# A change to a kernel

A Trainium2 kernel in Tile for eight cores. Each change is traced through the code before it is run; then its result is given, and at the end why.

## The inputs

From the reference program:

~~~python
kernel_name = 'mk_adaln_d1_jaxref_r4_8fd093'
~~~

The reference program's inputs, by name, type and shape, before any split over the cores:

~~~text
L0_attn_x: bfloat16 [4, 2048, 256]
L0_attn_Wq_down: bfloat16 [256, 1024]
L0_attn_Wk_down: bfloat16 [256, 1024]
L0_attn_Wv_down: bfloat16 [256, 1024]
L0_attn_Wq_up_c: bfloat16 [64, 8]
L0_attn_Wq_up_e: bfloat16 [64, 8]
L0_attn_Wk_up_c: bfloat16 [64, 8]
L0_attn_Wk_up_e: bfloat16 [64, 8]
L0_attn_Wv_up: bfloat16 [64, 16]
L0_attn_Wc: bfloat16 [256, 256]
L0_ffn_gate_w: bfloat16 [12, 256]
L0_ffn_expert_bias: bfloat16 [12]
L0_ffn_w1: bfloat16 [8, 512, 256]
L0_ffn_w2: bfloat16 [8, 256, 512]
L0_c: bfloat16 [4, 256]
L0_wmod: bfloat16 [256, 1536]
~~~

## The kernel

This version passes the check below. Parts that the changes do not touch are left out, as marked.

~~~python
import contextlib
import numpy as np
import ml_dtypes
import concourse.bass as bass
import concourse.tile as tile
from concourse import mybir
F32 = mybir.dt.float32
BF = mybir.dt.bfloat16
F16 = mybir.dt.float16
I32 = mybir.dt.int32
ACT = mybir.ActivationFunctionType
ALU = mybir.AluOpType
AX = mybir.AxisListType
PS = bass.MemoryType.PSUM
SHIFT = 45.0
DEN_MAX = 1e30
NSUB = 32
NP = "L0_attn_"
CH = [(0, 256), (256, 256), (512, 256), (768, 128), (896, 128)]
LAG = 6
DVE_BUDGET = [1200.0, 800.0, 750.0, 750.0, 750.0]
BUDGET = [1500.0, 750.0, 680.0, 680.0, 680.0]
GAP = "gap"
def input_shard_spec():
    e8 = ("core_a", "core_b", "hbm")
    return {
        "L0_attn_x": (("core_a", "core_b"), None, None),
        "L0_c": (("core_a", "core_b"), None),
        "L0_ffn_w1": (e8, None, None),
        "L0_ffn_w2": (e8, None, None),
    }
def _tables():
# ... lines 33 to 63 left out
    rep = lambda a: np.tile(a, (1, 4, 1)).astype(np.float16)
# ... lines 65 to 67 left out
def kernel(tc, ins, outs):
    nc = tc.nc
    out = outs[0]
    T = _tables()
    dram = {k: nc.inline_tensor(v, name="tab_" + k) for k, v in T.items()}
    par = nc.sync.snap(nc.sync.partition_id() % 2)
    PE, DVE, ACTE, POOL = nc.tensor, nc.vector, nc.scalar, nc.gpsimd
    def open_pools(st):
        e = st.enter_context
        return (e(tc.tile_pool(name="work", bufs=2)), e(tc.tile_pool(name="pt", bufs=8)),
                e(tc.tile_pool(name="aps", bufs=1, space=PS)), e(tc.tile_pool(name="mps", bufs=1, space=PS)))
    def open_s(st):
        return st.enter_context(tc.tile_pool(name="sps", bufs=2, space=PS))
    with contextlib.ExitStack() as es:
        es.enter_context(tc.manual_schedule())
        cp = es.enter_context(tc.tile_pool(name="const", bufs=1))
        es2 = contextlib.ExitStack()
        wp, pp, aps, mps = open_pools(es2)
        sps = None
        pend = []
        half = []
        tail = [False]
        rot = {"i": 0, "f": 0, "ffn": False}
        def bank(i, dt):
            return mps.tile([128, 512 if dt == F32 else 1024], dt, name=f"b{i}")
        def flush_pend():
            while pend:
                f, k = pend.pop(0)
                f(k)
        def mm_ps(dt=F32, hold=False):
            rot["i"] += 1
            i = rot["i"] % 3
            if rot.get(i) and pend:
                flush_pend()
            rot[i] = hold
            return bank(i, dt)
        def f1_ps():
            if tail[0]:
                return big_ps()
            return mm_ps(F32, True)
        def big_ps(dt=F32):
            if sps is None:
                return pps.tile([128, 512 if dt == F32 else 1024], dt, name="f")
            if not half:
                for t in (s_pair(), s_pair()):
                    half.append(t)
                half[:] = [t[:, k, :] for k in range(2) for t in half]
            half.append(half.pop(0))
            ps = half[-1]
            return ps if dt == F32 else ps.bitcast(dt)
        def s_pair():
            return sps.tile([128, 2, 512], F32, name="s")
        xin = ins[NP + "x"][0]
        xw = xin.rearrange("(w i two) c -> two i w c", two=2, i=64)
        X = cp.tile([128, 16, 256], BF, name="X")
        def load_x(a, b):
            nc.sync.dma_start(out=X[0:64, a:b, :], in_=xw[bass.ds(par, 1), :, a:b, :].squeeze(0))
            nc.sync.dma_start(out=X[64:128, a:b, :], in_=xw[bass.ds(1 - par, 1), :, a:b, :].squeeze(0))
        pro = contextlib.ExitStack()
        pps = pro.enter_context(tc.tile_pool(name="pps", bufs=4, space=PS))
        prp = pro.enter_context(tc.tile_pool(name="pro", bufs=1))
        load_x(0, 4)
        cT = cp.tile([128, 2], BF, name="cT")
        ACTE.dma_start(out=cT[:], in_=ins["L0_c"].rearrange("o (h p) -> p (o h)", p=128), allow_slow_non_contiguous=True)
        idb = cp.tile([128, 128], BF, name="idb")
        ACTE.dma_start(out=idb[:], in_=dram["idb"][:, :])
        wu = {}
        wd = {}
        wmod = cp.tile([128, 2, 1536], BF, name="wmod")
        wmv = ins["L0_wmod"].rearrange("(h p) l -> p h l", p=128)
        def load_wu(n, eng):
            d = 16 if n == "v_up" else 8
            wu[n] = prp.tile([128, d], BF, name="wu" + n)
            eng.dma_start(out=wu[n][0:64, :], in_=ins[f"{NP}W{n}"][:, :])
            eng.dma_start(out=wu[n][64:128, :], in_=ins[f"{NP}W{n}"][:, :])
        def load_wd(n):
            wd[n] = prp.tile([128, 2, 1024], BF, name="wd" + n)
            wv = ins[f"{NP}W{n}_down"].rearrange("(h p) l -> p h l", p=128)
            for a in ((0, 512) if n == "k" else (0,)):
                b = 512 if n == "k" else 1024
                nc.sync.dma_start(out=wd[n][:, :, a:a + b], in_=wv[:, :, a:a + b])
        load_wu("k_up_c", POOL)
        load_wu("k_up_e", POOL)
        load_wu("q_up_c", POOL)
        load_wu("q_up_e", POOL)
        load_wd("k")
        load_wd("q")
        nc.sync.dma_start(out=wmod[:, :, 0:512], in_=wmv[:, :, 0:512])
        idh = cp.tile([128, 128], F16, name="idh")
        nc.sync.dma_start(out=idh[:], in_=dram["idh"][:, :])
        tk = cp.tile([128, 2048], F16, name="tk")
        cq = cp.tile([128, 1024], F16, name="cq")
        sq = cp.tile([128, 1024], F16, name="sq")
        mask = cp.tile([128, 64], BF, name="mask")
        tri = cp.tile([128, NSUB], F32, name="tri")
        onec = cp.tile([128, 1], F32, name="onec")
        bsel = cp.tile([128, 4], F16, name="bsel")
        def load_tab(t, n, a, b):
            nc.sync.dma_start(out=t[:, a:b], in_=dram[n][bass.ds(par, 1), :, a:b].squeeze(0))
        nc.sync.dma_start(out=onec[:], in_=dram["onec"][:, :])
        nc.sync.dma_start(out=bsel[:], in_=dram["bsel"][:, :])
        load_tab(tk, "tk", 0, 512)
        load_tab(cq, "cq", 0, 256)
        load_tab(sq, "sq", 0, 256)
        load_wd("v")
        load_wu("v_up", nc.sync)
        nc.sync.dma_start(out=tri[:], in_=dram["tri"][:, :])
        load_tab(mask, "mask", 0, 64)
        load_x(4, 8)
        load_tab(tk, "tk", 512, 1024)
        load_tab(cq, "cq", 256, 512)
        load_tab(sq, "sq", 256, 512)
        w1n = cp.tile([128, 4, 256], BF, name="w1n")
        nc.sync.dma_start(out=w1n[:], in_=ins["L0_ffn_w1"][0].rearrange("(b p) c -> p b c", p=128))
        w2n = cp.tile([128, 2, 512], BF, name="w2n")
        nc.sync.dma_start(out=w2n[:], in_=ins["L0_ffn_w2"][0].rearrange("(b p) f -> p b f", p=128))
        nc.sync.dma_start(out=wmod[:, :, 512:1536], in_=wmv[:, :, 512:1536])
        load_x(8, 16)
        load_tab(tk, "tk", 1024, 2048)
        load_tab(cq, "cq", 512, 1024)
        load_tab(sq, "sq", 512, 1024)
        XO = cp.tile([128, 8, 256], BF, name="XO")
        nc.sync.dma_start(out=XO[:], in_=xin.rearrange("(j r two) c -> two r j c", two=2, r=128)[bass.ds(par, 1)].squeeze(0))
        wc = cp.tile([128, 2, 256], BF, name="wc")
        nc.sync.dma_start(out=wc[:], in_=ins[NP + "Wc"].rearrange("(h p) l -> p h l", p=128))
        gw = cp.tile([12, 256], BF, name="gw")
        nc.sync.dma_start(out=gw[:], in_=ins["L0_ffn_gate_w"][:, :])
        eb = cp.tile([128, 12], BF, name="eb")
        nc.sync.dma_start(out=eb[:], in_=ins["L0_ffn_expert_bias"][:].partition_broadcast(128))
        bd = {}
        spec = {"ka": (32, [(0, "k_up_c", 0), (8, "k_up_e", 0), (16, "k_up_e", 1)]),
                "qa": (32, [(0, "q_up_c", 0), (8, "q_up_e", 0), (16, "q_up_e", 0)]),
                "qb": (32, [(8, "q_up_e", 1), (16, "q_up_e", 1)]),
                "v": (16, [(0, "v_up", 0)])}
        for vn, (width, _) in spec.items():
            bd[vn] = prp.tile([128, 2 * width], F16, name="bd" + vn)
            POOL.memset(bd[vn][:], 0.0)
        def bd_fill(vn):
            width, parts = spec[vn]
            for hh in range(2):
                sl = slice(64 * hh, 64 * hh + 64)
                for (off, src, rot) in parts:
                    s = wu[src]
                    o = bd[vn][sl, hh * width + off:hh * width + off + s.shape[1]]
                    if not rot:
                        POOL.tensor_copy(out=o, in_=s[sl, :])
                    else:
                        ov = o.rearrange("p (i two) -> p i two", two=2)
                        sv = s[sl, :].rearrange("p (i two) -> p i two", two=2)
                        POOL.tensor_scalar(out=ov[:, :, 0], in0=sv[:, :, 1], scalar1=-1.0, scalar2=None, op0=ALU.mult)
                        POOL.tensor_copy(out=ov[:, :, 1], in_=sv[:, :, 0])
        for vn in ("ka", "qa", "qb"):
            bd_fill(vn)
        kblk = [cp.tile([128, 4 * NSUB], F16, name=f"kblk{g}") for g in range(4)]
        mzs = [cp.tile([128, 4, 128], F16, name=f"mz{i}") for i in range(2)]
        for m in mzs:
            POOL.memset(m[:], 0.0)
        bd_fill("v")
        zer = cp.tile([128, 272], BF, name="zer")
        POOL.memset(zer[:], 0.0)
        V = cp.tile([128, 16, 16, 17], BF, name="V")
        POOL.memset(V[:, :, :, 16:17], 1.0)
        th0 = wp.tile([128, 2], F32, name="th0")
        ACTE.activation(th0[:], cT[:], ACT.Tanh, scale=0.5)
        DVE.scalar_tensor_tensor(out=th0[:], in0=th0[:], scalar=1.0, in1=cT[:], op0=ALU.add, op1=ALU.mult)
        sc = cp.tile([128, 2], BF, name="sc")
        DVE.tensor_scalar(out=sc[:], in0=th0[:], scalar1=0.5, scalar2=None, op0=ALU.mult)
        modc = cp.tile([128, 4, 2], F32, name="modc")
        def mod_cols(ks, ms):
            ps = mm_ps()
            for k, m in zip(ks, ms):
                for h in range(2):
                    for kk in range(2):
                        PE.matmul(ps[:, 2 * k + h:2 * k + h + 1], wmod[:, kk, m * 256 + h * 128:m * 256 + h * 128 + 128], sc[:, kk:kk + 1], start=kk == 0, stop=kk == 1)
            k0 = ks[0]
            DVE.tensor_scalar(out=modc[:, k0, :], in0=ps[:, 2 * k0:2 * k0 + 2], scalar1=0.0, scalar2=None, op0=ALU.add)
            DVE.tensor_scalar(out=modc[:, k0 + 1, :], in0=ps[:, 2 * k0 + 2:2 * k0 + 4], scalar1=1.0, scalar2=None, op0=ALU.add)
        nhalf = cp.tile([128, 4], F32, name="nhalf")
        POOL.memset(nhalf[:], -0.5)
        def rsqrt(dst, src, n, eng=None):
            if eng is POOL:
                v = wp.tile([128, n], F32, name=f"rs_v{n}")
                POOL.tensor_scalar(out=v[:], in0=src, scalar1=1e-5, scalar2=None, op0=ALU.add)
                POOL.tensor_tensor(out=dst, in0=v[:], in1=nhalf[:, 0:n], op=ALU.pow)
                return
            v = wp.tile([128, n], F32, name=f"rs_v{n}")
            DVE.tensor_scalar(out=v[:], in0=src, scalar1=1e-5, scalar2=None, op0=ALU.add)
            y = wp.tile([128, n], I32, name=f"rs_y{n}")
            DVE.tensor_scalar(out=y[:], in0=v[:].bitcast(I32), scalar1=1, scalar2=None, op0=ALU.arith_shift_right)
            DVE.tensor_scalar(out=y[:], in0=y[:], scalar1=-1.0, scalar2=float(0x5F3759DF), op0=ALU.mult, op1=ALU.add)
            yf = y[:].bitcast(F32)
            t = wp.tile([128, n], F32, name=f"rs_t{n}")
            for it in range(2):
                o = dst if it == 1 else yf
                DVE.tensor_tensor(out=t[:], in0=yf, in1=yf, op=ALU.mult)
                DVE.scalar_tensor_tensor(out=t[:], in0=t[:], scalar=-0.5, in1=v[:], op0=ALU.mult, op1=ALU.mult)
                DVE.scalar_tensor_tensor(out=o, in0=t[:], scalar=1.5, in1=yf, op0=ALU.add, op1=ALU.mult)
        hT = cp.tile([128, 2, 16, 128], F16, name="hT")
        lnt = {}
        def ln_stats(a, b, eng=None):
            n = b - a
            st = wp.tile([128, n, 6], F32, name=f"st{n}")
            mv = wp.tile([128, n, 2], F32, name=f"mv{n}")
            for w in range(n):
                if w % 2 == 0:
                    yield (0, 680, "")
                DVE.bn_stats(out=st[:, w, :], in_=X[:, a + w, :])
            yield GAP
            for w in range(n):
                DVE.bn_aggr(out=mv[:, w, :], in_=st[:, w, :])
            rstd = wp.tile([128, n], F32, name=f"rstd{n}")
            rsqrt(rstd[:], mv[:, :, 1], n, eng or POOL)
            for w in range(n):
                lnt[a + w] = (mv[:, w, 0:1], rstd[:, w:w + 1])
            yield GAP
            yield GAP
        zt = {}
        def ln_z(i, eng=None):
            z = wp.tile([128, 256], F16, name="z", bufs=6)
            (eng or DVE).tensor_scalar(out=z[:], in0=X[:, i, :], scalar1=lnt[i][0], scalar2=lnt[i][1], op0=ALU.subtract, op1=ALU.mult)
            zt[i] = z
        def ln_t(a, ps):
            for w in range(4):
                for h in range(2):
                    PE.transpose(ps[:, h * 512 + w * 128:h * 512 + w * 128 + 128], zt[a + w][:, h * 128:h * 128 + 128], idh[:])
        def ln_h(a, h, ps, dve=False):
            if dve:
                DVE.tensor_scalar(out=hT[:, h, a:a + 4, :].rearrange("p a b -> p (a b)"), in0=ps[:, h * 512:h * 512 + 512], scalar1=modc[:, 1, h:h + 1], scalar2=modc[:, 0, h:h + 1], op0=ALU.mult, op1=ALU.add)
                return
            ACTE.activation(hT[:, h, a:a + 4, :].rearrange("p a b -> p (a b)"), ps[:, h * 512:h * 512 + 512], ACT.Identity, bias=modc[:, 0, h:h + 1], scale=modc[:, 1, h:h + 1])
        dT = {}
        def fold_t(n, eng_copy):
            dT[n] = prp.tile([128, 8, 256], F16, name="wdT" + n)
            for i in range(2):
                ps = big_ps(BF)
                for b in range(4):
                    for h in range(2):
                        PE.transpose(ps[:, b * 256 + h * 128:b * 256 + h * 128 + 128], wd[n][:, h, (4 * i + b) * 128:(4 * i + b) * 128 + 128], idb[:])
                eng_copy(out=dT[n][:, 4 * i:4 * i + 4, :].rearrange("p a b -> p (a b)"), in_=ps[:])
        weff = {}
        def fold_m(vn, n, eng_copy):
            width = spec[vn][0]
            weff[vn] = cp.tile([128, 2, 16 * width], F16, name="weff" + vn)
            for h in range(2):
                ps = big_ps()
                for b in range(8):
                    PE.matmul(ps[:, b * 2 * width:(b + 1) * 2 * width], dT[n][:, b, h * 128:h * 128 + 128], bd[vn][:], start=True, stop=True)
                eng_copy(out=weff[vn][:, h, :], in_=ps[:, 0:16 * width])
        act_copy = lambda out, in_: ACTE.copy(out, in_)
        dve_copy = lambda out, in_: DVE.tensor_copy(out=out, in_=in_)
        kT = [cp.tile([128, 16, 128], F16, name=f"kT{g}") for g in range(4)]
        qT = [cp.tile([128, 1024], F16, name=f"qT{g}") for g in range(4)]
        def k_proj(g, a, b):
            n = 128 * (b - a)
            ps = mm_ps()
            for h in range(2):
                PE.matmul(ps[:, 0:n], weff["ka"][:, h, g * 128:g * 128 + 128], hT[:, h, a:b, :], start=h == 0, stop=h == 1)
            DVE.scalar_tensor_tensor(out=kT[g][:, a:b, :].rearrange("p a b -> p (a b)"), in0=ps[:, 0:n], scalar=onec[:], in1=tk[:, 128 * a:128 * b], op0=ALU.add, op1=ALU.mult)
        def v_proj(w2):
            ps = mm_ps()
            for w in range(2):
                for h in range(2):
                    PE.matmul(ps[:, w * 256:w * 256 + 256], hT[:, h, 2 * w2 + w, :], weff["v"][:, h, :], start=h == 0, stop=h == 1)
            ACTE.copy(V[:, 2 * w2:2 * w2 + 2, :, 0:16], ps[:].rearrange("p (w h d) -> p w h d", w=2, h=16))
        def kblk_fill(g):
            POOL.tensor_tensor(out=kblk[g][:].rearrange("p (e k) -> p e k", e=4), in0=kT[g][:, 0, 0:NSUB].unsqueeze(1).to_broadcast([128, 4, NSUB]),
                               in1=bsel[:].unsqueeze(2).to_broadcast([128, 4, NSUB]), op=ALU.mult)
        mzi = [0]
        def q_steps(g, q0, w):
# ... lines 337 to 340 left out
            for h in range(2):
                PE.matmul(pa[:, 0:w], weff["qa"][:, h, g * 128:g * 128 + 128], hT[:, h, q0 // 64:(q0 + w) // 64, 0:64], start=h == 0, stop=h == 1)
            ta = wp.tile([128, 256], F16, name="ta")
            DVE.tensor_tensor(out=ta[:, 0:w], in0=pa[:, 0:w], in1=cq[:, cs], op=ALU.mult)
            yield (1.03 * w, 1.9 * w, "m")
            pb = mm_ps()
            for h in range(2):
                PE.matmul(pb[:, 0:w], weff["qb"][:, h, g * 128:g * 128 + 128], hT[:, h, q0 // 64:(q0 + w) // 64, 0:64], start=h == 0, stop=h == 1)
            tb = wp.tile([128, 256], F16, name="tb")
            DVE.tensor_tensor(out=tb[:, 0:w], in0=pb[:, 0:w], in1=sq[:, cs], op=ALU.mult)
            DVE.tensor_tensor(out=qT[g][:, cs], in0=ta[:, 0:w], in1=tb[:, 0:w], op=ALU.add)
            for _ in range(4):
                yield GAP
            yield (60 * nj, 300 + 180 * nj, "m")
            ps = mm_ps()
            for j in range(nj):
                PE.matmul(ps[:, j * 4 * NSUB:(j + 1) * 4 * NSUB], qT[g][:, q0 + 128 * j:q0 + 128 * j + 128], kblk[g][:], start=True, stop=True)
            mx = wp.tile([128, 4, 4], F32, name="mx")
            src = ps[:, 0:nj * 4 * NSUB].rearrange("p (j h k) -> p j h k", j=nj, h=4)
            if q0 == 0:
                tm = wp.tile([128, 4, NSUB], F32, name="tm")
                DVE.tensor_tensor(out=tm[:], in0=src[:, 0], in1=tri[:].unsqueeze(1).to_broadcast([128, 4, NSUB]), op=ALU.add)
                DVE.tensor_reduce(out=mx[:, 1:nj, :], in_=src[:, 1:nj], axis=AX.X, op=ALU.max)
                DVE.tensor_reduce(out=mx[:, 0, :], in_=tm[:], axis=AX.X, op=ALU.max)
            else:
                DVE.tensor_reduce(out=mx[:, 0:nj, :], in_=src, axis=AX.X, op=ALU.max)
            mz = mzs[mzi[0] % 2]
            mzi[0] += 1
            DVE.tensor_scalar(out=mz[:, 0:nj, :].rearrange("p j (h r) -> p j h r", r=32)[:, :, :, 24], in0=mx[:, 0:nj, :], scalar1=SHIFT, scalar2=-1.0, op0=ALU.add, op1=ALU.mult)
            for _ in range(4):
                yield GAP
            yield (60 * nj, 1.25 * w, "m")
            psr = mm_ps()
            for j in range(nj):
                PE.matmul(psr[:, j * 128:j * 128 + 128], mz[:, j, :], idh[:], start=True, stop=True)
            DVE.tensor_tensor(out=qT[g][:, cs], in0=qT[g][:, cs], in1=psr[:, 0:w], op=ALU.add)
        def prep(g, ka, kb, q0, w):
            for a in range(ka, kb, 4):
                b = min(a + 4, kb)
                yield (131 * (b - a), 165 * (b - a) + 0, "m")
                k_proj(g, a, b)
                if a == 0:
                    kblk_fill(g)
            yield from q_steps(g, q0, w)
        def drain(gen):
            for _ in gen:
                pass
        drain(ln_stats(0, 4, DVE))
        for i in range(4):
            ln_z(i)
        fold_t("k", act_copy)
        fold_t("q", act_copy)
        mod_cols((0, 1), (0, 1))
        pz = mm_ps(F16)
        ln_t(0, pz)
        fold_m("ka", "k", dve_copy)
        for h in range(2):
            ln_h(0, h, pz, True)
        fold_m("qa", "q", act_copy)
        fold_m("qb", "q", act_copy)
        first = [prep(g, 0, 4, 0, 256) for g in range(4)]
        def adv(g):
            r = GAP
            while r == GAP:
                r = next(first[g], None)
            while r is not None and r != GAP:
                r = next(first[g], None)
        adv(0)
        adv(1)
        fold_t("v", act_copy)
        adv(0)
        adv(0)
        adv(2)
        fold_m("v", "v", act_copy)
        adv(1)
        adv(1)
        for w2 in range(2):
            v_proj(w2)
        WO = cp.tile([128, 2048], BF, name="WO")
        WT = cp.tile([128, 8, 2048], BF, name="WT")
        w1T = WT[:, :, 0:1024].rearrange("p e (h f) -> p e h f", h=2)
        w2T = WT[:, :, 1024:2048].rearrange("p e (b d) -> p e b d", b=4)
        pro.close()
        sps = open_s(es2)
        def expert_t():
            yield (550, 0, "m")
            ps = mm_ps(BF)
            for h in range(2):
                for b in range(4):
                    PE.transpose(ps[:, h * 512 + b * 128:h * 512 + b * 128 + 128], w1n[:, b, h * 128:h * 128 + 128], idb[:])
            act_copy(WO[:, 0:1024], ps[:])
            yield GAP
            yield (550, 0, "m")
            ps = mm_ps(BF)
            for b in range(4):
                for h in range(2):
                    PE.transpose(ps[:, b * 256 + h * 128:b * 256 + h * 128 + 128], w2n[:, h, b * 128:b * 128 + 128], idb[:])
            act_copy(WO[:, 1024:2048], ps[:])
            for p in range(4):
# ... lines 440 to 447 left out
        scb = cp.tile([128, 2, 128], BF, name="scb")
# ... lines 449 to 451 left out
        def consts():
# ... lines 453 to 455 left out
            def gate_bc(m, nm):
                ps = mm_ps()
                for kk in range(2):
                    PE.matmul(ps[:, 0:256], scb[:, kk, :], wmod[:, kk, m * 256:m * 256 + 256], start=kk == 0, stop=kk == 1)
                v = wp.tile([128, 256], F32, name="gab", bufs=1)
                ACTE.copy(v[:], ps[:, 0:256])
                s = wp.tile([128, 256], F32, name="gsg", bufs=1)
                g = cp.tile([128, 256], F32, name=nm)
# ... lines 464 to 471 left out
            gbh = cp.tile([128, 256], BF, name="gbh")
            POOL.tensor_scalar(out=gbh[:], in0=cst["gb"][:], scalar1=0.5, scalar2=None, op0=ALU.mult)
            dg = cp.tile([128, 2, 256], F16, name="dg")
# ... lines 475 to 481 left out
            wcg = cp.tile([128, 2, 256], F16, name="wcg")
# ... lines 483 to 486 left out
            gwT = cp.tile([128, 2, 12], F16, name="gwT")
            ps = mm_ps(BF)
            for h in range(2):
                PE.transpose(ps[:, h * 16:h * 16 + 12], gw[:, h * 128:h * 128 + 128], idb[0:12, 0:12])
            DVE.tensor_copy(out=gwT[:], in_=ps[:, 0:32].rearrange("p (h d) -> p h d", h=2)[:, :, 0:12])
            cst["gwT"] = gwT
            cst["gbh"] = gbh
        def scale_w2():
            for e in range(8):
                POOL.tensor_tensor(out=w2T[:, e], in0=w2T[:, e], in1=cst["gbh"][:].unsqueeze(1).to_broadcast([128, 4, 256]), op=ALU.mult)
                yield GAP
                yield GAP
# ... lines 499 to 513 left out
        def v_late(a, b):
            for w2 in range(a // 2, b // 2):
                yield (530, 0, "m")
                v_proj(w2)
        y = cp.tile([128, 8, 256], F16, name="y")
# ... lines 519 to 535 left out
        units = []
        for c in range(len(CH)):
            bl = bins_of(c)
            for g in range(4):
                for bi in range(0, len(bl), 2):
                    two = bl[bi:bi + 2]
                    sup = dict(c=c, g=g, segs=[s for b in two for s in b])
                    for pr in range(2):
                        o = 0
                        for k, b in enumerate(two):
                            units.append(dict(c=c, g=g, segs=b, pr=pr, sup=sup if pr + k == 0 else None, of=sup, o=o, late=2 * pr + k >= 2 * len(two) - 2, first=bi + pr + k == 0, last=bi + k == len(bl) - 1 and pr == 1))
                            o += sum(s[2] for s in b)
        start = {}
        for i, u in enumerate(units):
            start.setdefault((u["c"], u["g"]), i)
        def emit_s(u):
            sup = u["sup"]
            if sup is None:
                return
            g = sup["g"]
            half.clear()
            ss = [s_pair() for _ in range(2)]
            o = 0
            for kb, q0, w in sup["segs"]:
                for e in range(4):
                    rw = slice(32 * e, 32 * e + 32)
                    PE.matmul(ss[e // 2][:, e % 2, o:o + w], kT[g][rw, kb, :], qT[g][rw, q0:q0 + w], start=True, stop=True, skip_group_check=True)
                o += w
            sup["P"] = []
            for s in ss:
                P = pp.tile([128, 2, 512], BF, name="P")
                ACTE.activation(P[:, :, 0:o], s[:, :, 0:o], ACT.Exp)
                sup["P"].append(P)
        def emit_mask(u):
            P = u["of"]["P"][u["pr"]]
            o = u["o"]
            for kb, q0, w in u["segs"]:
                if kb * 64 >= CH[u["c"]][0]:
                    DVE.tensor_tensor(out=P[:, :, o:o + 64], in0=P[:, :, o:o + 64], in1=mask[:].unsqueeze(1).to_broadcast([128, 2, 64]), op=ALU.min)
                o += w
        accs = {}
        rc = cp.tile([128, 8, 16, 1], F32, name="rc")
        def emit_pv(u):
            c, g = u["c"], u["g"]
            Q0, W = CH[c]
            nj = W // 128
            if u["first"]:
                acc = accs[0] = aps.tile([128, 4, 4, 17], F32, name="acc")
                n = nj * 68
                PE.matmul(acc[:].rearrange("p a b c -> p (a b c)")[:, 0:n], zer[:, 0:128], zer[:, 0:n], start=True, stop=False, skip_group_check=True)
            acc = accs[0]
            P = u["of"]["P"][u["pr"]]
            o = u["o"]
            for kb, q0, w in u["segs"]:
                q = q0 - Q0
                e0 = q + w
                while q < e0:
                    n = 128 - q % 128
                    for e in range(2):
                        hd = 2 * u["pr"] + e
                        oo = o + q - (q0 - Q0)
                        PE.matmul(acc[q % 128:q % 128 + n, q // 128, hd, :], P[:, e, oo:oo + n], V[:, kb, 4 * g + hd, :],
                                  start=False, stop=False, skip_group_check=True)
                    q += n
                o += w
            if u["last"]:
                r = rc[:, Q0 // 128:Q0 // 128 + nj, 4 * g:4 * g + 4]
                DVE.reciprocal(r, acc[:, 0:nj, :, 16:17])
                DVE.tensor_tensor(out=y[:, Q0 // 128:Q0 // 128 + nj, 64 * g:64 * g + 64].rearrange("p j (h d) -> p j h d", h=4), in0=acc[:, 0:nj, :, 0:16],
                                  in1=r.to_broadcast([128, nj, 4, 16]), op=ALU.mult)
        ff = {}
        def gaps(c):
            if c < len(CH) - 1:
                yield GAP
                yield GAP
        def pre(c):
            q0, w = CH[c]
            nj = w // 128
            J = q0 // 128
            rot["ffn"] = True
            x1 = fp.tile([128, 2, 256], F32, name="x1", bufs=2)[:, 0:nj]
            yT = fp.tile([128, 2, 256], F16, name="yT")[:, :, 0:w]
            yield (120 * nj, 300 * nj, "m")
            ps = mm_ps(F16)
            for j in range(nj):
                for h in range(2):
                    PE.transpose(ps[:, h * 512 + j * 128:h * 512 + j * 128 + 128], y[:, J + j, h * 128:h * 128 + 128], idh[:])
            DVE.tensor_copy(out=yT, in_=ps[:].rearrange("p (h n) -> p h n", h=2)[:, :, 0:w])
            yield from gaps(c)
            yield from gaps(c)
            st = fp.tile([128, 4, 6], F32, name="st2")
            mv = fp.tile([128, 4, 2], F32, name="mv2")
            n2 = min(2, nj)
            for j2 in range((nj + 1) // 2):
                if c == len(CH) - 1:
                    warm = mm_ps()
                    for _ in range(6):
                        PE.matmul(warm[:, 0:272], zer[:, 0:128], zer[:], start=True, stop=True)
                yield (270 * n2, 680 * n2, "m")
                ps = mm_ps()
                for jj in range(n2):
                    j = 2 * j2 + jj
                    for h in range(2):
                        PE.matmul(ps[:, jj * 256:jj * 256 + 256], yT[:, h, j * 128:j * 128 + 128], cst["wcg"][:, h, :], start=h == 0, stop=h == 1)
                DVE.tensor_tensor(out=x1[:, 2 * j2:2 * j2 + n2, :], in0=ps[:, 0:256 * n2].rearrange("p (a b) -> p a b", a=n2), in1=XO[:, J + 2 * j2:J + 2 * j2 + n2, :], op=ALU.add)
                for jj in range(n2):
                    DVE.bn_stats(out=st[:, 2 * j2 + jj, :], in_=x1[:, 2 * j2 + jj, :])
            yield from gaps(c)
            for j in range(nj):
                DVE.bn_aggr(out=mv[:, j, :], in_=st[:, j, :])
            rstd = fp.tile([128, 4], F32, name="rstd2")
            rsqrt(rstd[:, 0:nj], mv[:, 0:nj, 1], nj, POOL if c else DVE)
            yield from gaps(c)
            yield from gaps(c)
            z2 = fp.tile([128, 2, 256], F16, name="z2")
# ... lines 651 to 656 left out
            if c == len(CH) - 1:
                warm = mm_ps()
                for _ in range(14):
                    PE.matmul(warm[:, 0:272], zer[:, 0:128], zer[:], start=True, stop=True)
            h2T = fp.tile([128, 2, 256], F16, name="h2T", bufs=2)
            yield (120 * nj, 150 + 2.4 * w, "m")
            ps = mm_ps(F16)
            for j in range(nj):
                for h in range(2):
                    PE.transpose(ps[:, h * 512 + j * 128:h * 512 + j * 128 + 128], z2[:, j, h * 128:h * 128 + 128], idh[:])
            for h in range(2):
                DVE.tensor_scalar(out=h2T[:, h, 0:w], in0=ps[:, h * 512:h * 512 + w], scalar1=modc[:, 3, h:h + 1], scalar2=modc[:, 2, h:h + 1], op0=ALU.mult, op1=ALU.add)
            yield from gaps(c)
            yield from gaps(c)
            gt = fp.tile([128, 4, 12], F32, name="gt", bufs=2)[:, 0:nj]
            wz = fp.tile([128, 4], F32, name="wz", bufs=2)
            R = fp.tile([128, 2, 256], BF, name="R", bufs=2)[:, 0:nj]
# ... lines 674 to 676 left out
            for j in range(nj):
                for h in range(2):
                    PE.matmul(ps[:, j * 12:j * 12 + 12], h2T[:, h, j * 128:j * 128 + 128], cst["gwT"][:, h, :], start=h == 0, stop=h == 1)
            sh = [128, nj, 12]
            lg = fp.tile([128, 4, 12], F32, name="lg")[:, 0:nj]
            DVE.tensor_tensor(out=lg, in0=ps[:, 0:12 * nj].rearrange("p (a b) -> p a b", a=nj), in1=eb[:].unsqueeze(1).to_broadcast(sh), op=ALU.add)
            t8 = fp.tile([128, 4, 8], F32, name="t8")
            for j in range(nj):
                DVE.max(out=t8[:, j, :], in_=lg[:, j, :])
            gv = fp.tile([128, 4, 12], F32, name="gv")[:, 0:nj]
            mk = fp.tile([128, 4, 12], F32, name="mk")[:, 0:nj]
# ... lines 688 to 693 left out
            if c == len(CH) - 1:
                df = fp.tile([128, 1], F32, name="df")
# ... lines 696 to 707 left out
            sm = fp.tile([128, 4], F32, name="sm")[:, 0:nj]
# ... lines 709 to 713 left out
        def main(c):
            q0, w = CH[c]
            nj = w // 128
            J = q0 // 128
# ... lines 718 to 723 left out
            def second(e, j2):
                ps = mm_ps()
                for jj in range(n2):
                    j = n2 * j2 + jj
                    if e == 8:
                        for h in range(2):
                            PE.matmul(ps[:, jj * 256:jj * 256 + 256], h2T[:, h, j * 128:j * 128 + 128], cst["dg"][:, h, :], start=h == 0, stop=h == 1)
                    else:
                        for b in range(4):
                            PE.matmul(ps[:, jj * 256:jj * 256 + 256], hid[e][:, b, j * 128:j * 128 + 128], w2T[:, e, b, :], start=b == 0, stop=b == 3)
                for jj in range(n2):
                    j = n2 * j2 + jj
                    g = wz[:, j:j + 1] if e == 8 else gt[:, j, e:e + 1]
                    DVE.scalar_tensor_tensor(out=R[:, j, :] if e == 7 else x1[:, j, :], in0=ps[:, jj * 256:jj * 256 + 256], scalar=g, in1=x1[:, j, :], op0=ALU.mult, op1=ALU.add)
            def act_half(k):
                if k not in cur:
                    return
                e, b0, ps = cur.pop(k)
                if c == len(CH) - 1:
                    ACTE.activation(hid[e][:, b0:b0 + nb, :].rearrange("p b n -> p (b n)"), ps, ACT.Silu)
                    return
                t = fp.tile([128, 512], F16, name="tht", bufs=3)
                ACTE.activation(t[:], ps, ACT.Tanh, scale=0.5)
                DVE.scalar_tensor_tensor(out=hid[e][:, b0:b0 + nb, :].rearrange("p b n -> p (b n)"), in0=t[:], scalar=1.0, in1=ps, op0=ALU.add, op1=ALU.mult)
            todo = [(8, j2) for j2 in range(nj // n2)]
            for k, (e, b0) in enumerate(steps):
                if b0 == 0 and e >= 3:
                    while any(t[0] == 8 or t[0] <= e - 3 for t in todo):
                        if ff.get("gate", -1) < c:
# ... lines 753 to 758 left out
                if b0 == 0:
                    hid[e] = fp.tile([128, 1024], F16, name="hid", bufs=4)[:, 0:4 * w]
                    hid[e] = hid[e].rearrange("p (b n) -> p b n", b=4)
                ps = f1_ps()
                for b in range(nb):
                    for h in range(2):
                        PE.matmul(ps[:, b * w:b * w + w], w1T[:, e, h, (b0 + b) * 128:(b0 + b) * 128 + 128], h2T[:, h, 0:w], start=h == 0, stop=h == 1)
                cur[k] = (e, b0, ps[:, 0:512])
                pend.append((act_half, k))
                if tail[0] and k >= 1:
                    act_half(k - 1)
                if k >= 3 and steps[k - 3][1] + nb == 4:
                    todo += [(steps[k - 3][0], j2) for j2 in range(nj // n2)]
                if todo and k >= 2 and ff.get("gate", -1) >= c:
                    t = todo.pop(0)
                    yield (n2 * (526 if t[0] < 8 else 263), n2 * 330, "m")
# ... lines 775 to 786 left out
        def gather(c, R, J, a, n):
            every = gp.tile([128, 8, 512], BF, name="every")[:, :, 0:n * 256]
# ... lines 789 to 792 left out
            def flush():
                ov = out.rearrange("b (j r two) c -> two j r b c", two=2, r=128)
                ev = every.rearrange("p (b two) (j d) -> p two j b d", two=2, j=n)
                for j in range(n):
                    for t in range(2):
                        eng = nc.sync if (c < len(CH) - 1 or t == 0) else ACTE
                        eng.dma_start(out=ov[t, J + a + j], in_=ev[:, t, j])
            flushes.append((now[0] + 30, flush))
        gathers = []
        def poll(force=False):
            while flushes and (force or flushes[0][0] <= now[0]):
                flushes.pop(0)[1]()
                if gathers and not flushes:
                    gather(*gathers.pop(0))
            if gathers and not flushes:
                gather(*gathers.pop(0))
                if force:
                    poll(True)
        flushes = []
        now = [0]
        fpool = {}
        class Lazy:
            def __init__(self, n):
                self.n = n
            def tile(self, *a, **k):
                if self.n not in fpool:
                    fpool[self.n] = es2.enter_context(tc.tile_pool(name=self.n, bufs=1))
                return fpool[self.n].tile(*a, **k)
        fp, gp = Lazy("ffn"), Lazy("gat")
        def chain(*gens):
            for gn in gens:
                yield from gn
        S0 = start
        NU = len(units)
        at = lambda n: (lambda i: i >= n)
        D = 8
        done = set()
        aft = lambda n, *names: (lambda i: i >= n and all(x in done for x in names))
        even, odd = [], []
        for c, (q0, lead) in enumerate(((0, 99), (256, 24), (512, 32), (768, 32))):
            for g in range(4):
                if (c, g) in ((0, 0), (0, 1)):
                    continue
                gen = (lambda g=g: first[g]) if c == 0 else (lambda g=g, q0=q0: prep(g, q0 // 64, q0 // 64 + 4, q0, 256))
                (odd if g % 2 else even).append([gen, aft(S0[c, g] - lead, *([] if c == 0 else ["ln%d" % c])), S0[c, g] - (4 if c == 0 else D)])
        late = []
        for c in (1, 2, 3):
            w = 4 * c
            late.append([lambda w=w, c=c: chain(ln_late(w), mark("ln%d" % c)), aft(S0[c, 0] - (72 if c != 2 else 56)), S0[c, 0] - (12 if c == 1 else 30)])
            late.append([lambda w=w: v_late(w, w + 4), aft(S0[c, 0] - (8 if c == 1 else 30)), S0[c, 0]])
        misc = [
            [expert_t, aft(1), S0[1, 2]],
            [scale_w2, aft(0, "cst"), S0[3, 0]],
        ]
        misc2 = [[lambda: chain(consts(), mark("cst")), aft(12), S0[1, 2]]]
        def mark(n):
            done.add(n)
            yield GAP
        LAST = len(CH) - 1
        pres = [[(lambda c=c: pre(c)), aft(S0[c + 1, 0] + LAG + 2 if c < LAST else NU + LAG, "cst"), 10 ** 5] for c in range(LAST + 1)]
        mains = [[(lambda c=c: main(c)), (lambda i, c=c: ff.get("pre", -1) >= c), 10 ** 5] for c in range(LAST + 1)]
        streams = [late, even, odd, misc, misc2, mains, pres]
        used = [0]
        def peek(st, i):
            while st:
                j = st[0]
                if len(j) == 3:
                    if not j[1](i):
                        return None
                    j.append(j[0]())
                    j.append(next(j[3], None))
                if j[4] is not None:
                    return j[4]
                st.pop(0)
            return None
        def grant(st):
            j = st[0]
            j[4] = next(j[3], None)
        credit = dcredit = 0.0
        pvq = []
        for i in range(NU + LAG):
            now[0] = i
            flush_pend()
            if i < NU:
                for st_ in streams:
                    while st_ and st_[0][2] <= i:
                        if peek(st_, 10 ** 6) is not None:
                            grant(st_)
                emit_s(units[i])
            if 3 <= i <= NU + 2:
                emit_mask(units[i - 3])
            if i >= LAG:
                pvq.append(units[i - LAG])
            if pvq and not (len(pvq) <= 3 and pvq[0]["first"] and i > LAG and i < NU):
                while pvq:
                    emit_pv(pvq.pop(0))
            uu = units[min(i, NU - 1)]
            b = BUDGET[uu["c"]] * sum(t[2] for t in uu["segs"]) / 512
            credit = min(credit + b, 1000)
            dcredit = min(dcredit + DVE_BUDGET[uu["c"]], 1.5 * DVE_BUDGET[uu["c"]])
            m = 0
            tot = 0
            lim = 1 if rot["ffn"] else 2
            go = True
            blocked = set()
            while go:
                go = False
                for si, st_ in enumerate(streams):
                    if si in blocked or credit <= 0 or dcredit <= 0:
                        continue
                    r = peek(st_, i)
                    if r is None:
                        blocked.add(si)
                    elif r == GAP:
                        grant(st_)
                        blocked.add(si)
                    elif credit < 0.4 * r[0] or (r[2] == "m" and tot >= 2) or (r[2] == "f" and not uu["late"]):
                        continue
                    else:
                        if r[2] == "m":
                            m += 1
                            tot += 1
                        elif r[2] == "f":
                            m = 0
                        credit -= r[0]
                        dcredit -= r[1]
                        grant(st_)
                        go = True
            poll()
        flush_pend()
        tail[0] = True
        rmin = cp.tile([128, 1], F32, name="rmin")
        DVE.tensor_reduce(out=rmin[:], in_=rc[:].rearrange("p a b c -> p (a b c)"), axis=AX.X, op=ALU.min)
        unsafe = cp.tile([128, 2], BF, name="unsafe")
        DVE.tensor_scalar(out=unsafe[:], in0=rmin[:].to_broadcast([128, 2]), scalar1=DEN_MAX ** -1, scalar2=None, op0=ALU.is_lt)
        unsafe8 = cp.tile([128, 8, 2], BF, name="unsafe8")
        def spread():
            with tc.collective(replica_groups=[list(range(8))], shared_outs=[unsafe8[:]], sems=1) as cc:
                (recv,) = cc.sems
                inc = cc.remote_dma_broadcast_einops(unsafe8[:], unsafe[:], remote_sem=recv, repeat="R p f -> S p R f")
                cc.wait_inc(recv, inc, acquire=[unsafe8[:]])
        flag = cp.tile([1, 1], I32, name="flag")
        def flag_sum():
            ps = mm_ps()
            PE.matmul(ps[0:1, 0:16], V[:, 0, 0, 16:17], unsafe8[:].rearrange("p a b -> p (a b)"), start=True, stop=True)
            DVE.tensor_reduce(out=flag[:], in_=ps[0:1, 0:16], axis=AX.X, op=ALU.max)
        dum = wp.tile([128, 2], F32, name="th0")
        ACTE.activation(dum[:], cT[:], ACT.Silu)
        late_steps = 0
        while any(streams):
            now[0] += 1
            if ff.get("gate", -1) == LAST:
                late_steps += 1
                if late_steps == 2:
                    spread()
                if late_steps == 8:
                    flag_sum()
            for st_ in streams:
                for _ in range(2):
                    if peek(st_, 10 ** 4) is not None:
                        grant(st_)
            if ff.get("gate", -1) == LAST:
                poll()
        for k in range(late_steps + 1, 9):
            {2: spread, 8: flag_sum}.get(k, lambda: None)()
        poll(True)
        def redo():
            mq = fp.tile([128, 2, 256], F32, name="x1", bufs=2)
            for e in range(2):
                nc.sync.dma_start(out=mq[:, e, :], in_=dram["maskq"][bass.ds(par, 1)].squeeze(0))
            ms = fp.tile([128, 2, 256], F32, name="x1", bufs=2)
            for g in range(4):
                for j in range(8):
                    qb = fp.tile([128, 2, 256], F16, name="z2")[:].rearrange("p a (b n) -> p (a b) n", b=2)
                    POOL.tensor_tensor(out=qb, in0=qT[g][:, 128 * j:128 * j + 128].unsqueeze(1).to_broadcast([128, 4, 128]), in1=bsel[:].unsqueeze(2).to_broadcast([128, 4, 128]), op=ALU.mult)
                    pm = wp.tile([128, 4, NSUB], F32, name="tm")
                    for k in range(j + 1):
                        for e in range(0, 4, 2):
                            ps = mm_ps()
                            for i in range(2):
                                PE.matmul(ps[:, 256 * i:256 * i + 256], qb[:, e + i, :], kT[g][:, 2 * k:2 * k + 2, :], start=True, stop=True)
                            sv = ps[:].rearrange("p (a b) -> p a b", a=2)
                            if k == j:
# ... lines 976 to 978 left out
                    mx = wp.tile([128, 4, 4], F32, name="mx")
# ... lines 980 to 982 left out
                    psr = mm_ps()
                    PE.matmul(psr[:, 0:128], mz[:, 0, :], idh[:], start=True, stop=True)
                    cs = slice(128 * j, 128 * j + 128)
                    DVE.tensor_tensor(out=qT[g][:, cs], in0=qT[g][:, cs], in1=psr[:, 0:128], op=ALU.add)
# ... lines 987 to 1000 left out
        with tc.If(bad > 0):
            es2 = contextlib.ExitStack()
            wp, pp, aps, mps = open_pools(es2)
            sps = open_s(es2)
            redo()
            es2.close()
~~~

## The check

Each version is built for the chip and then run in the instruction-level simulator with its race detector on. The run must end, and the outputs must be finite and agree with the reference within bounds. A version can fail by a data race, a semaphore race, a deadlock, NaN or inf, wrong values, a read of memory that it has not written, or a refusal by the build. The simulator fills memory that was never written with NaN and refuses most reads of bytes that still belong to an earlier tile. Tile gives a tile its slot at its first write; tiles of one tag take their slots in the order in which the code first writes them, while other ready work may be reordered; a deadlock over slots is found when the kernel is built.

## Change 1, to the kernel above

~~~diff
--- before.py
+++ after.py
@@ -126,6 +126,8 @@
         pro = contextlib.ExitStack()
         pps = pro.enter_context(tc.tile_pool(name="pps", bufs=4, space=PS))
         prp = pro.enter_context(tc.tile_pool(name="pro", bufs=1))
+        zer = cp.tile([128, 272], BF, name="zer")
+        DVE.memset(zer[:], 0.0)
         load_x(0, 4)
         cT = cp.tile([128, 2], BF, name="cT")
         ACTE.dma_start(out=cT[:], in_=ins["L0_c"].rearrange("o (h p) -> p (o h)", p=128), allow_slow_non_contiguous=True)
@@ -223,8 +225,6 @@
         for m in mzs:
             POOL.memset(m[:], 0.0)
         bd_fill("v")
-        zer = cp.tile([128, 272], BF, name="zer")
-        POOL.memset(zer[:], 0.0)
         V = cp.tile([128, 16, 16, 17], BF, name="V")
         POOL.memset(V[:, :, :, 16:17], 1.0)
         th0 = wp.tile([128, 2], F32, name="th0")
@@ -385,6 +385,9 @@
         def drain(gen):
             for _ in gen:
                 pass
+        warm = big_ps()
+        for _ in range(20):
+            PE.matmul(warm[:, 0:272], zer[:, 0:128], zer[:], start=True, stop=True)
         drain(ln_stats(0, 4, DVE))
         for i in range(4):
             ln_z(i)
@@ -580,9 +583,11 @@
             Q0, W = CH[c]
             nj = W // 128
             if u["first"]:
-                acc = accs[0] = aps.tile([128, 4, 4, 17], F32, name="acc")
+                accs[2] = True
+                bank_ = accs[1] = aps.tile([128, 512], F32, name="acc")
+                acc = accs[0] = bank_[:, 0:272].rearrange("p (a b c) -> p a b c", a=4, b=4)
                 n = nj * 68
-                PE.matmul(acc[:].rearrange("p a b c -> p (a b c)")[:, 0:n], zer[:, 0:128], zer[:, 0:n], start=True, stop=False, skip_group_check=True)
+                PE.matmul(bank_[:, 0:n], zer[:, 0:128], zer[:, 0:n], start=True, stop=False, skip_group_check=True)
             acc = accs[0]
             P = u["of"]["P"][u["pr"]]
             o = u["o"]
@@ -599,6 +604,7 @@
                     q += n
                 o += w
             if u["last"]:
+                accs[2] = False
                 r = rc[:, Q0 // 128:Q0 // 128 + nj, 4 * g:4 * g + 4]
                 DVE.reciprocal(r, acc[:, 0:nj, :, 16:17])
                 DVE.tensor_tensor(out=y[:, Q0 // 128:Q0 // 128 + nj, 64 * g:64 * g + 64].rearrange("p j (h d) -> p j h d", h=4), in0=acc[:, 0:nj, :, 0:16],
@@ -919,6 +925,9 @@
                         grant(st_)
                         go = True
             poll()
+            if i >= LAG and i < S0[1, 1] and accs[2]:
+                for _ in range(4):
+                    PE.matmul(accs[1][:, 0:136], zer[:, 0:128], zer[:, 0:136], start=False, stop=False, skip_group_check=True)
         flush_pend()
         tail[0] = True
         rmin = cp.tile([128, 1], F32, name="rmin")
~~~

### Trace

1. The diff, hunk by hunk.
 - Hunk 1 creates `zer` ([128, 272] BF, pool `const`) right after `prp` opens and fills it with `DVE.memset`.
 - Hunk 2 removes the later `zer` tile and its `POOL.memset`.
 - Hunk 3 takes a tile from `big_ps()` and issues 20 matmuls of 272 columns into it, before `drain(ln_stats(0, 4, DVE))`.
 - Hunk 4 makes the accumulator a [128, 512] F32 tile `bank_`, still named "acc", with `acc` a view of its first 272 columns. It sets `accs[1]` and `accs[2]`.
 - Hunk 5 sets `accs[2] = False` at a group's last unit.
 - Hunk 6 adds, after `poll()`, four matmuls per trip into `accs[1][:, 0:136]` with `start=False`, for i from LAG up to `S0[1, 1]`.

2. `zer`. Who writes the bytes before the first read? `DVE.memset(zer[:], 0.0)` covers all 272 columns on 128 partitions. It precedes in code the hunk 3 matmuls, the accumulator openings in `emit_pv`, and the `warm` matmuls of `pre`. The write on VectorE and the reads on TensorE meet on a tracked tile, so Tile derives the wait. The name `zer` is bound once in `kernel`, and the removed block held no other instruction, only this tile and its memset. The pool still holds one 544-byte `zer` per partition, so the total does not grow. A bf16 memset to SBUF is ordinary VectorE work. Neighbours on DVE come later and touch other tiles; on POOL, the `mzs` memsets, `bd_fill("v")` and the `V` memset remain and do not use `zer`.

3. The warm-up in hunk 3. At this point `sps` is None, so `big_ps` takes `pps.tile([128, 512], F32, name="f")`, one 2 KiB bank. Bank count: `aps` 1, `mps` 3 (b0, b1, b2), `pps` 4, total 8. The request adds no slot, only one more use of tag "f".
 Does this extra use block a later one? The order of "f" tiles becomes: warm, two from `fold_t("k")`, two from `fold_t("q")`, and so on. The second tile of `fold_t("q")` is the fifth and takes the warm slot. Its release depends on the 20 matmuls, which need only `zer`. They stand earlier on the same PE queue and wait for nothing that comes after. Later "f" tiles are each evacuated by a copy before reuse, so no cycle forms.

4. Operands of hunk 3: stationary `zer[:, 0:128]`, moving `zer[:, 0:272]`, both bf16 in SBUF; output 272 fp32 = 1088 bytes in one bank. Each has `start=True, stop=True`, so nothing accumulates, and the tile is never read. The next owner of the slot, a transpose of `wd["q"]`, overwrites all 1024 bf16 columns before its copy reads them. `pps` closes at `pro.close()`, and the banks pass to `sps` under Tile's tracking. The name `warm` is an outer local here and a separate local inside `pre`.

5. The accumulator's shape. 512 × 4 = 2048 bytes is exactly the bank that the earlier 1088-byte tile was padded to. The view `bank_[:, 0:272].rearrange("p (a b c) -> p a b c", a=4, b=4)` gives c = 272/16 = 17, the old layout with the same strides. The opening matmul writes `bank_[:, 0:n]`, n = 68·nj: 136 for the 256-wide chunks, 68 for the 128-wide. Reads at the end are `acc[:, 0:nj, ...]`, whose highest column is 68·nj − 1, so columns n..511 stay unread. Indexing a view further is a form that other printed lines use (`x1 = fp.tile(...)[:, 0:nj]`, then `x1[:, j, :]`).

6. Is `accs[2]` set when hunk 6 first reads it? The condition needs i ≥ 6. At i = 6, `pvq` holds units[0]; the deferral requires `i > LAG`, false at 6, so `emit_pv(units[0])` runs. That unit has bi, pr, k all 0, hence `first` is true and `accs[1]`, `accs[2]` are set. Earlier trips stop at `i >= LAG`. No missing key.

7. Do four zero matmuls alter sums? Trips with i < `S0[1, 1]` emit PV units up to i − 6, so only chunk 0 (all g) and chunk 1 with g = 0 can be open, W = 256, n = 136. The opening `start=True` matmul wrote columns 0..135 on 128 partitions, so every has-written bit there is set. The Trainium skill's PSUM page states that a matmul without `first_mm` adds where the bit is set. The product is 0 × 0 summed, so +0 is added to finite partial sums. With `start=False` no bits are cleared, so later PV matmuls still accumulate.

8. Can the writes reach a finished or replaced accumulator? A middle trip: the group's last unit is emitted, `accs[2]` becomes False, and the reciprocal and multiply on DVE are emitted. Next trips may defer a `first` unit while `len(pvq) <= 3`; during them `accs[2]` is False, so no matmul is issued. If one `while pvq` loop emits last and then first, `accs[1]` is rebound to the new tile with `accs[2]` True. The four matmuls then target the new bank, after its opening matmul on the same PE queue. That opening must wait for the old tile's release, which includes the DVE reads (`bufs=1`).
 Final trip: i = `S0[1, 1]` − 1, the last with the extra matmuls; the group then closes with its ordinary last unit. Its DVE read is ordered after all PE writes to the tile by tracking.

9. Could TensorE and VectorE meet in the acc bank? All extra writes precede in code the DVE reads of that tile, and the next tile's writes follow them through the release. The skill's collision rule concerns simultaneous accesses by two engines, and both directions carry a wait. Between TensorE writes, the extra matmuls use K = 128 rows, as the PV matmuls do with `P` and `V`, so no two row tiles write the bank.

10. Left-out lines: the missing part of `redo` may call `emit_pv`. The printed function still sets `accs[0]` with the same shape from the rebound `aps`, and nothing after the main loop reads `accs[2]` in the printed code.

11. Weighing. No fault was found. The riskiest new access is the `start=False` write into the live accumulator; `if i >= LAG and i < S0[1, 1] and accs[2]` together with `accs[2] = False` at `u["last"]` keeps it inside an open 136-column group, where zero is added. The forecast is a pass, with small residual doubt for the unseen lines.

Verdict before the run: it passes the check (chance of passing: 92 in 100).

### Result

The version passed the check.

## Why change 1 passed

A near version produced NaN or inf:

~~~text
concourse.bass_interp.WorkerFailure: Worker process crashed during simulation: 1 (exit code 1), 4 (exit code 1), 5 (exit code 1), 7 (exit code 1)
Worker 1 raised bass_rust.NonfiniteError: rc_568 has 16 nonfinite elements, 0.09765625%
(The other workers' errors are in this exception's `raised`, and on stderr.)
~~~

From that version to this one:

~~~diff
--- before.py
+++ after.py
@@ -584,4 +584,5 @@
             nj = W // 128
             if u["first"]:
+                accs[2] = True
                 bank_ = accs[1] = aps.tile([128, 512], F32, name="acc")
                 acc = accs[0] = bank_[:, 0:272].rearrange("p (a b c) -> p a b c", a=4, b=4)
@@ -604,4 +605,5 @@
                 o += w
             if u["last"]:
+                accs[2] = False
                 r = rc[:, Q0 // 128:Q0 // 128 + nj, 4 * g:4 * g + 4]
                 DVE.reciprocal(r, acc[:, 0:nj, :, 16:17])
@@ -924,7 +926,7 @@
                         go = True
             poll()
-            if i >= LAG and i < S0[1, 1]:
-                for _ in range(2):
-                    PE.matmul(accs[1][:, 272:512], zer[:, 0:128], zer[:, 0:240], start=True, stop=True, skip_group_check=True)
+            if i >= LAG and i < S0[1, 1] and accs[2]:
+                for _ in range(4):
+                    PE.matmul(accs[1][:, 0:136], zer[:, 0:128], zer[:, 0:136], start=False, stop=False, skip_group_check=True)
         flush_pend()
         tail[0] = True
~~~

The easiest place to break is a filler matmul issued into the accumulator bank while a PV group is open. `emit_pv` opens the group with one `start=True` matmul over `bank_[:, 0:n]`. Every PV matmul after it uses `start=False` and relies on the bits set there.

The near version put `start=True` matmuls on `accs[1][:, 272:512]`. Those columns are disjoint from the sums, but they are in the same 2 KiB bank. The Trainium skill's PSUM page says that a first-flag matmul clears the written bits of the whole bank in each quadrant it touches, whichever bytes it writes. So the next PV matmuls overwrote their columns instead of adding.

The message fits: `rc_568` has 16 nonfinite elements, 0.09765625%, which makes 16384, the 128 × 2 × 4 × 16 of `r.to_broadcast([128, nj, 4, 16])` with nj = 2, so one reciprocal repeated 16 times. Likely the pieces that remained after an overwrite held only zero probabilities for that entry, so the ones column of `V` gave a denominator of 0 and `DVE.reciprocal` gave inf; whether by the mask or by underflow of the exponential is not shown, since the tables are left out. The message names only `rc`.

This version writes `accs[1][:, 0:136]` with `start=False`. It clears no bit. Up to `S0[1, 1]` only 256-wide chunks are open, so n = 136 and all those bits are set; the zero product of `zer` is added. `accs[2]` keeps the filler out between `last` and the next `first`. Whether `start=False` would suffice without `accs[2]` is not run.

On a chip. No chip run of this version is shown, and a pass in the simulator leaves that open.

The trace in hindsight. The forecast was right. Step 7 decided it: "With `start=False` no bits are cleared", together with n = 136 for the chunks reachable before `S0[1, 1]`. Recounted, those are chunk 0 and chunk 1 with g = 0, and 68 × 2 = 136. Step 10 rested on left-out lines of `redo`; the pass settles that doubt only as far as the simulated run executed that path. The pass also agrees with steps 3 and 6: the extra "f" tile caused no slot deadlock, and `accs[2]` was set at i = 6.

To carry over. When filler matmuls are put into a PSUM bank that holds an open accumulation, check their start flag against the whole bank, not only against the columns they write. A `start=False` filler leaves the sums alone where it writes only columns the opening matmul covered and adds zero.
